# A change to a kernel

A Trainium2 kernel in raw Bass. Each change is traced through the code before it is run; then its result is given, and at the end why.

## The inputs

From the reference program:

~~~python
kernel_name = 'mk_adaln_attn_ffn_d1_seqx_r2_f6b2fd'
~~~

The reference program's inputs, by name, type and shape:

~~~text
x: float32 [8, 512, 512]
itok_B_0_30: int32 [8]
condB_zX: float32 [8]
condB_zY: float32 [8]
condB_zR: float32 [8]
L0_cond_weights: float32 [32, 512, 512]
L0_attn_time_maa_k: float32 [1, 1, 512]
L0_attn_time_maa_v: float32 [1, 1, 512]
L0_attn_time_maa_r: float32 [1, 1, 512]
L0_attn_time_maa_g: float32 [1, 1, 512]
L0_attn_time_decay: float32 [16, 1]
L0_attn_time_faaaa: float32 [16, 1]
L0_attn_Wr: float32 [512, 512]
L0_attn_Wk: float32 [512, 512]
L0_attn_Wv: float32 [512, 512]
L0_attn_Wg: float32 [512, 512]
L0_attn_Wo: float32 [512, 512]
L0_attn_ln_w: float32 [512]
L0_attn_ln_b: float32 [512]
L0_ffn_Wr: float32 [512, 8]
L0_ffn_br: float32 [8]
L0_ffn_W1: float32 [8, 512, 512]
L0_ffn_b1: float32 [8, 512]
L0_ffn_W2: float32 [8, 512, 512]
L0_ffn_b2: float32 [8, 512]
~~~

## The kernel

This version passes the check below. Parts that the changes do not touch are left out, as marked.

~~~python
from contextlib import ExitStack
import numpy as np
import concourse.bass as bass
from concourse import mybir
F32 = mybir.dt.float32
F32R = mybir.dt.float32r
I32 = mybir.dt.int32
ACT = mybir.ActivationFunctionType
ALU = mybir.AluOpType
AX = mybir.AxisListType
P = 128
B, T, D = 8, 512, 512
KT = D // P
H, N = 16, 32
G = P // N
E = 8
CAP = B * T // E
EW = D + 4
META_GATE, META_TOKEN = D, D + 1
# ... lines 20 to 24 left out
C_ID, C_TRI, C_BLK, C_LAG, C_GT, C_Q = (128 * i for i in range(6))
# ... lines 26 to 31 left out
def shape_constants():
# ... lines 33 to 36 left out
    parts = [p == q, p < q, p // N == q // N, np.maximum(q - p - 1, 0), q > p, q + 0 * p,
             P - 1 - p, one * (E - np.arange(E)), one * (CAP * np.arange(E)), B * T + KT * p + r,
             B * T + KT * p + r + 1, B * T + CAP + KT * p + r + 1]
# ... lines 40 to 42 left out
class Step:
    def __init__(self, reg, off):
        self.reg, self.off = reg, off
    def __sub__(self, k):
        return Step(self.reg, self.off - k)
    def __add__(self, k):
        return Step(self.reg, self.off + k)
    def at(self, per, k):
        return self.reg * per + (self.off * per + k)
    def exists(self):
        return not isinstance(self.reg, int) or 0 <= self.reg + self.off < B
    def index(self):
        return self.reg + self.off
def wait(eng, sem, value):
    if isinstance(value, int) and value <= 0:
        return
    eng.wait_ge(sem, value)
def build(nc, x, subj, zxyr, wcond, maa, wproj, wo, decay_heads, decay_rows, bonus, ln_wb, router_w,
          router_b, w1, b1, w2, b2, consts, out):
    slots = nc.dram_tensor("slots", (2 * B * T, EW), F32).ap()
    ctx, attention_memory, experts_memory = ExitStack(), ExitStack(), ExitStack()
    with ctx:
        def sb(name, shape, dt=F32):
            return ctx.enter_context(nc.sbuf_tensor(name, shape, dt))
        def sb_a(name, shape, dt=F32):
            return attention_memory.enter_context(nc.sbuf_tensor(name, shape, dt))
        def sb_e(name, shape, dt=F32):
            return experts_memory.enter_context(nc.sbuf_tensor(name, shape, dt))
        def sem(name):
            return ctx.enter_context(nc.semaphore(name))
# ... lines 73 to 84 left out
        zs = sb("zs", [P, 3, B])
        zq = sb("zq", [P, 2, B])
        rw_sb = sb("rw_sb", [P, KT, E])
        rb_sb = sb("rb_sb", [P, E])
        subj_sb = sb("subj_sb", [1, B], I32)
# ... lines 90 to 93 left out
        trash = sb("trash", [P, KT])
# ... lines 95 to 99 left out
        p_hi = sb_a("p_hi", [P, 4, KT, D], F32R)
        p_lo = sb_a("p_lo", [P, 4, KT, D], F32R)
        wo_sb = sb_a("wo_sb", [P, KT, D])
        with ExitStack() as overlaid:
            xw = overlaid.enter_context(nc.sbuf_tensor("xw", [P, 2, KT, T], F32))
        mix_hi = sb_a("mix_hi", [P, RING, T], F32R)
        mix_lo = sb_a("mix_lo", [P, RING, T], F32R)
        hs = sb_a("hs", [P, KT, T + 1])
        kr = sb_a("kr", [P, 2, KT, T])
        v_sb = sb_a("v_sb", [P, KT, D])
        decay = sb_a("decay", [P, KT, G, P])
        att = sb_a("att", [P, KT, G * P])
        rbd = sb_a("rbd", [P, KT, G, P])
        rdec = sb_a("rdec", [P, 2, KT, P])
        kdec = sb_a("kdec", [P, D])
        state = sb_a("state", [P, 2, KT, P])
        st_new = kdec
        st_old = sb_a("st_old", [P, D])
        mixed = (kdec, st_old)
        zt = sb_a("zt", [P, KT, T])
        yc = sb_a("yc", [P, 2, D])
        sq = sb_a("sq", [P, 2, D])
        x1h = sb_a("x1h", [P, KT + 2, D])
        du = sb_a("du", [P, KT, EW])
        rpow = sb_a("rpow", [P, KT, P])
# ... lines 125 to 130 stand in the diff
        w_hi = sb_e("w_hi", [P, 2, 2, KT, D], F32R)
        sb_e("under_wo_sb", [P, KT, D])
        rows_sb = sb_e("rows_sb", [P, 2, KT * EW])
        w_lo = sb_e("w_lo", [P, 2, 2, KT, D], F32R)
        xt_hi = sb_e("xt_hi", [P, KT, CAP], F32R)
        xt_lo = sb_e("xt_lo", [P, KT, CAP], F32R)
        ht = sb_e("ht", [P, KT, CAP])
        ht_hi = sb_e("ht_hi", [P, KT, CAP], F32R)
        ht_lo = sb_e("ht_lo", [P, KT, CAP], F32R)
        res = sb_e("res", [P, 2, KT, D])
        b2_sb = sb_e("b2_sb", [P, 2, D])
        experts_memory.close()
        bank = [ctx.enter_context(nc.psum_tensor(f"bank{i}", [P, 512], F32)) for i in range(8)]
        LOW, HIGH = bank[:4], bank[4:]
        ident = cst[:, C_ID:C_ID + P]
        tri = cst[:, C_TRI:C_TRI + P]
        blk = cst[:, C_BLK:C_BLK + P]
        s_cst = sem("s_cst")
        s_cst2 = sem("s_cst2")
        s_subj = sem("s_subj")
# ... lines 151 to 154 left out
        s_halo = sem("s_halo")
        s_scat = sem("s_scat")
        s_init = sem("s_init")
# ... lines 158 to 203 left out
        s_ein = [sem(f"s_ein{i}") for i in range(2)]
        s_add = [sem(f"s_add{i}") for i in range(2)]
        s_whi = sem("s_whi")
        s_wlo = sem("s_wlo")
        s_etr = sem("s_etr")
        s_xhi = sem("s_xhi")
        s_xlo = sem("s_xlo")
        s_up = sem("s_up")
        s_relu = sem("s_relu")
        s_hlo = sem("s_hlo")
        s_down = sem("s_down")
        s_b2 = sem("s_b2")
        s_gate = sem("s_gate")
        s_tok = sem("s_tok")
        block = ctx.enter_context(nc.Block())
        N_ZERO = 16 * (E + 2)
        N_TAB = 2 + 2 * H + 3
        n_cst, n_cst2 = 6 * 16, 5 * 16
        def used_wait(eng, b, p, tt):
            if tt < KT - 1:
# ... lines 224 to 229 stand in the diff
        def attention_bodies(eng, body):
            for b in range(2):
                body(Step(0, b))
            with eng.Fori(0, B - 3) as i:
                body(Step(i, 2))
            for b in range(B - 1, B + 2):
                body(Step(0, b))
        def load_weights(sp, t, e):
            n = t.index() * 2 + e
            sp.dma_start(w_raw[:, e, 0, :, :],
                         w1[bass.ds(n, 1)].rearrange("a (k p) f -> p (a k) f", p=P)).then_inc(s_we[e], 16)
            sp.dma_start(w_raw[:, e, 1, :, :],
                         w2[bass.ds(n, 1)].rearrange("a (k p) f -> p (a k) f", p=P)).then_inc(s_we[e], 16)
        def load_rows(sp, t, e):
            n = t.index() * 2 + e
            sp.dma_start(rows_sb[:, e, :],
                         slots[bass.ds(n * CAP, CAP)].rearrange("(p r) c -> p (r c)", r=KT)).then_inc(s_ein[e], 16)
            sp.dma_start(b2_sb[:, e, :], b2[bass.ds(n, 1)].to_broadcast([P, D])).then_inc(s_ein[e], 16)
        @block.sync
        def _(sp):
            sp.dma_start(subj_sb[:], subj).then_inc(s_subj, 16)
            for r in range(KT):
                sp.dma_start(xw[:, 0, r, :], x[0].rearrange("(p r) t -> p r t", r=KT)[:, r, :]).then_inc(s_xw, 16)
# ... lines 253 to 257 left out
            sp.dma_start(zs[:], zxyr.to_broadcast([P, 3, B])).then_inc(s_cst, 16)
            sp.wait_ge(s_subj, 16)
            def load_xw(b):
                s = sp.value_load(subj_sb[0:1, bass.ds(b.index(), 1)], min_val=0, max_val=wcond.shape[0] - 1)
                xs = x[bass.ds(b.index(), 1)].rearrange("a (p r) t -> (a p) r t", r=KT)
                ws = wcond[bass.ds(s, 1)].rearrange("a (p r) t -> (a p) r t", r=KT)
                for r in range(KT):
                    if (b - 1).exists():
                        used_wait(sp, b - 1, PG_, r)
                        sp.dma_start(xw[:, 0, r, :], xs[:, r, :]).then_inc(s_xw, 16)
                    sp.dma_start(xw[:, 1, r, :], ws[:, r, :]).then_inc(s_xw, 16)
# ... lines 269 to 273 left out
            sp.dma_start(trash[:], consts[:, C_TOK:C_TOK + KT]).then_inc(s_cst2, 16)
# ... lines 275 to 279 left out
            def body(b):
                if (b - 1).exists():
# ... lines 282 to 285 left out
                    sp.dma_start(x1h[:, 1:KT + 1, :],
                                 x[bass.ds((b - 1).index(), 1)].rearrange("a (p r) t -> (a p) r t", r=KT)
                                 ).then_inc(s_resid, 16)
                    sp.wait_ge(s_x1, (b - 1).at(4, 4))
                    sp.dma_start(out[bass.ds((b - 1).index() * T, T)].rearrange("(p r) t -> p r t", r=KT),
                                 x1h[:, 1:KT + 1, :]).then_inc(s_store, 16)
                    for lo, hi in ((1, 113), (113, P)):
                        sp.dma_start(x1h[lo:hi, 0, :], x1h[lo - 1:hi - 1, KT, :]).then_inc(s_halo, 16)
                    for lo, hi in ((0, 112), (112, P - 1)):
                        sp.dma_start(x1h[lo:hi, KT + 1, :], x1h[lo + 1:hi + 1, 1, :]).then_inc(s_halo, 16)
                    sp.dma_start(x1h[0:1, 0, :], x1h[0:1, 2, :]).then_inc(s_halo, 16)
                    sp.dma_start(x1h[P - 1:P, KT + 1, :], x1h[P - 1:P, KT - 1, :]).then_inc(s_halo, 16)
# ... lines 298 to 301 left out
            with sp.Fori(0, B - 3) as i:
                body(Step(i, 2))
            for b in range(B - 1, B + 2):
                if b == B:
                    sp.wait_ge(s_proj, 16 * B)
# ... lines 307 to 309 left out
            sp.wait_ge(s_scat, 64 * B + N_ZERO)
# ... lines 311 to 321 left out
            sp.wait_ge(s_store, 16 * B)
        @block.tensor
        def _(pe):
# ... lines 325 to 328 left out
            def cond_tile(b, m, dst):
                if m == 0:
                    pe.wait_ge(s_xw, b.at(128, 128))
                for r in range(KT):
                    last = pe.matmul(dst[:], xw[:, 0, r, m * P:(m + 1) * P], xw[:, 1, r, :], start=r == 0, stop=r == KT - 1)
                last.then_inc(s_cond, 1)
            def project(b, p, banks, free, between=None):
                pe.wait_ge(s_plo, p + 1)
                for tt in range(KT):
                    pe.wait_ge(s_mix, b.at(16, 4 * p + tt + 1))
                    j = (4 * p + tt) % RING
                    for m in range(KT):
                        if tt == 0:
                            free(m)
                        ms = slice(m * P, (m + 1) * P)
                        if p == PV_:
                            operands = (mix_hi[:, j, ms], mix_lo[:, j, ms], p_hi[:, p, tt, :], p_lo[:, p, tt, :])
                        else:
                            operands = (p_hi[:, p, tt, ms], p_lo[:, p, tt, ms], mix_hi[:, j, :], mix_lo[:, j, :])
                        ins = split_product(banks[m][:], *operands, tt == 0, tt == KT - 1)
                        if tt == KT - 1:
# ... lines 350 to 356 stand in the diff
                pe.wait_ge(s_z, b.at(4, 4))
                for r in range(KT):
                    nxt = b + 1
                    if nxt.exists():
                        pe.wait_ge(s_pev, nxt.at(16, 4 * PR_ + r + 1))
                    else:
                        wait(pe, s_sd, b.at(4, 4))
                        wait(pe, s_st, b.at(5, 5))
                    for k in range(KT):
                        last = pe.matmul(LOW[r][:], zt[:, k, r * P:(r + 1) * P], wo_sb[:, k, :],
                                         start=k == 0, stop=k == KT - 1)
                    last.then_inc(s_o, 1)
            def logits(b):
                for k in range(KT):
                    if (b + 2).exists():
                        wait(pe, s_pev, (b + 2).at(16, 4 * PG_ + k + 1))
                    elif (b + 1).exists():
                        pe.wait_ge(s_mask, (b + 1).at(16, 16))
                    else:
                        pe.wait_ge(s_dev, (b - 1).at(4, k + 1))
# ... lines 377 to 383 stand in the diff
                else:
                    pe.wait_ge(s_rt, (b - 1).at(NR, 12))
                pe.wait_ge(s_cst2, n_cst2)
                for k in range(KT):
                    pe.wait_ge(s_dev, b.at(4, k + 1))
                    for r in range(KT):
                        last = pe.matmul(LOW[0][:, r * E:(r + 1) * E], dut[:, k % 2, r * P:(r + 1) * P],
                                         rw_sb[:, k, :], start=k == 0 and r == 0, stop=k == KT - 1,
                                         skip_group_check=True)
                    last.then_inc(s_log, 1)
            def prefix(b):
                pe.wait_ge(s_rt, b.at(NR, 8))
                if (b + 1).exists():
                    pe.wait_ge(s_x1, (b + 1).at(4, 2))
                pe.matmul(LOW[1][:, 0:E], tri, cnt[:], start=True, stop=False, skip_group_check=True)
                pe.matmul(LOW[1][:, E:2 * E], ones[:], cnt[:], start=False, stop=True,
                          skip_group_check=True).then_inc(s_pre, 1)
            def scores(b, c):
                for g in range(KT):
                    if c > 0:
# ... lines 404 to 410 left out
                    pe.matmul(HIGH[g][:], kr[:, 0, g, c * P:(c + 1) * P],
# ... lines 412 to 420 left out
            def k_transpose(b, c):
                bank_of_state(b, c)
                for g in range(KT):
                    last = pe.transpose(LOW[2][:, g * P:(g + 1) * P], kr[:, 0, g, c * P:(c + 1) * P], ident)
# ... lines 425 to 459 left out
            def variance(b, c):
                pe.wait_ge(s_sq, b.at(8, 2 * c + 2))
                pe.matmul(LOW[c % 2][:], blk_mean[:], sq[:, c % 2, :], start=True, stop=True).then_inc(s_var, 1)
# ... lines 463 to 469 left out
            def body(b):
                if b.exists():
# ... lines 472 to 487 left out
                    def last_variance():
                        if (b - 1).exists():
                            variance(b - 1, KT - 1)
                    project(b, PV_, HIGH, free_v, last_variance)
                else:
                    if (b - 1).exists():
                        variance(b - 1, KT - 1)
# ... lines 495 to 499 left out
                if b.exists():
                    project(b, PG_, HIGH, free_g)
# ... lines 502 to 504 left out
                    if (b - 2).exists():
                        prefix(b - 2)
                    return
                for c in range(KT):
                    if c == KT - 1 and (b + 1).exists():
                        cond_bank(b, c)
                        cond_tile(b + 1, c, LOW[3])
                    scores(b, c)
                    if c < KT - 1:
                        k_transpose(b, c)
                    if c > 0:
                        from_scores(b, c - 1)
                    elif (b - 2).exists():
                        prefix(b - 2)
                    if c < KT - 1 and (b + 1).exists():
                        cond_bank(b, c)
                        cond_tile(b + 1, c, LOW[3])
                    if 0 < c < KT - 1:
                        variance(b, c - 1)
                    if c < KT - 1:
# ... lines 525 to 532 stand in the diff
                    pe.wait_ge(s_init, 2)
                cond_tile(Step(0, 0), m, LOW[m])
            attention_bodies(pe, body)
            def e_transpose(t, e, first):
                pe.wait_ge(s_ein[e], t.at(32, 32))
                rows = rows_sb[:, e, :].rearrange("p (r c) -> p r c", r=KT)
                for k in range(KT):
                    if not first:
                        pe.wait_ge(s_relu, t.at(16, 8 * (e - 1) + 2 * k + 2))
                    for r in range(KT):
                        last = pe.transpose(LOW[k][:, r * P:(r + 1) * P], rows[:, r, k * P:(k + 1) * P], ident)
                    last.then_inc(s_etr, 1)
            def e_up(t, e):
                pe.wait_ge(s_wlo, t.at(4, 2 * e + 1))
                pe.wait_ge(s_xlo, t.at(8, 4 * e + 4))
                for k in range(KT):
                    for m in range(KT):
                        ins = split_product(LOW[m][:], w_hi[:, e, 0, k, m * P:(m + 1) * P],
                                            w_lo[:, e, 0, k, m * P:(m + 1) * P], xt_hi[:, k, :], xt_lo[:, k, :],
                                            k == 0, k == KT - 1)
                        if k == KT - 1:
                            ins.then_inc(s_up, 1)
            def e_down(t, e, part, first):
                if part == 0:
                    pe.wait_ge(s_wlo, t.at(4, 2 * e + 2))
                for m in (2 * part, 2 * part + 1):
                    pe.wait_ge(s_hlo, t.at(8, 4 * e + m + 1))
                    for r in range(KT):
                        if m == 0 and not first:
                            pe.wait_ge(s_b2, t.at(8, 4 * (e - 1) + r + 1))
                        ins = split_product(HIGH[r][:], ht_hi[:, m, r * P:(r + 1) * P],
# ... lines 564 to 577 left out
            pe.wait_ge(s_dev, 4 * B)
            pe.wait_ge(s_rt, NR * B)
# ... lines 580 to 585 left out
        def _(act):
# ... lines 587 to 598 left out
            def h_evac(b, m, src):
# ... lines 600 to 602 left out
                act.activation(hs[:, m, 1:T + 1], src[:], ACT.Copy).then_inc(s_hev, 1)
# ... lines 604 to 621 left out
            act.wait_ge(s_init, 2)
# ... lines 623 to 639 left out
                        act.activation(zt[:, m, :].rearrange("p (r q) -> p r q", r=KT),
                                       banks[m][:].rearrange("p (q r) -> p r q", r=KT), ACT.Gelu).then_inc(s_pev, 1)
                    else:
                        o = v_sb[:, m, :] if p == PV_ else kr[:, p - PK_, m, :]
                        act.activation(o, banks[m][:], ACT.Copy).then_inc(s_pev, 1)
            def lap_factor(b, r):
                if r == 0:
                    act.wait_ge(s_x1, b.at(4, 4))
                    after_attention(act, b + 1)
                if r >= 2:
                    act.wait_ge(s_lap, b.at(20, 5 * (r - 2) + 5))
                act.sem_inc(s_act_on, 1)
                act.wait_ge(s_tab, N_TAB)
                act.activation(lq[:, r % 2, :], x1h[:, r + 1, :], ACT.Identity, bias=zq[:, 1, bass.ds(b.index(), 1)],
                               scale=zq[:, 0, bass.ds(b.index(), 1)]).then_inc(s_lq, 1)
            def du_evac(b):
                for k in range(KT):
                    act.wait_ge(s_dtr, b.at(4, k + 1))
                    if k >= 2:
                        act.wait_ge(s_log, b.at(4, k - 1))
# ... lines 660 to 666 stand in the diff
                    mix_high(b, 4)
                if before:
                    deviation(b - 1, KT - 1)
                if now:
                    mix_high(b, 5)
                if before:
                    affine(b - 1, KT - 2)
                if before and not now:
                    affine(b - 1, KT - 1)
                if now:
                    mix_high(b, 6)
                if now and not before:
                    p_high(PR_)
                if now:
                    proj_evac(b, PV_, HIGH)
                    mix_high(b, 7)
                    mix_high(b, 8)
                    mix_high(b, 9)
                if now and not before:
# ... lines 686 to 699 stand in the diff
                    r_spread(b, 0)
                    for t in range(12, 16):
                        mix_high(b, t)
                    proj_evac(b, PG_, HIGH)
                if (b - 2).exists():
# ... lines 705 to 710 stand in the diff
                        for w in range(2):
                            w_high(Step(0, 0), e, w)
                if b.exists():
                    for c in range(KT):
                        v_mix = c == KT - 1 and (b + 1).exists()
                        if v_mix:
                            h_evac(b + 1, c, LOW[3])
                            mix_high(b + 1, 0)
                            mix_high(b + 1, 1)
                        if c >= 2:
                            affine(b, c - 2)
                        if c > 0:
                            squares(b, c - 1)
                        if v_mix:
                            mix_high(b + 1, 2)
                            mix_high(b + 1, 3)
                        if c < KT - 1:
                            r_spread(b, c + 1)
                        if c < KT - 1 and (b + 1).exists():
                            h_evac(b + 1, c, LOW[3])
# ... lines 731 to 760 left out
            def e_relu(t, e, first):
                for m in range(KT):
# ... lines 763 to 767 left out
                    b1_col = b1_sb[:, bass.ds(t.index() * 2 + e, 1), m]
                    act.activation(ht[:, m, :], LOW[m][:], ACT.Relu, bias=b1_col).then_inc(s_relu, 1)
                    act.activation(ht_hi[:, m, :], LOW[m][:], ACT.Relu, bias=b1_col).then_inc(s_relu, 1)
            def pair(t, last):
                for e in range(2):
                    e_relu(t, e, isinstance(t.reg, int) and t.off == 0 and e == 0)
# ... lines 774 to 789 left out
        def _(dve):
            dve.memset(hs[:, :, 0:1], 0.0).then_inc(s_init, 1)
            dve.memset(ones[:], 1.0).then_inc(s_init, 1)
            dve.memset(base[:], 1.0).then_inc(s_init, 1)
            dve.memset(du[:], 0.0).then_inc(s_init, 1)
            dve.memset(eps[:], GN_EPS).then_inc(s_init, 1)
            dve.memset(rbd[:], 0.0).then_inc(s_init, 1)
            dve.wait_ge(s_cst, n_cst)
            dve.tensor_scalar(blk_mean[:], blk, 1.0 / N, None, ALU.mult).then_inc(s_init, 1)
            dve.wait_ge(s_exp, 2)
            dve.tensor_scalar(rate_h[:, 1, :], rate_h[:, 0, :], HUGE_RATE, -1.0, ALU.min, ALU.mult).then_inc(s_tab, 1)
            dve.tensor_scalar(rate_p[:, 1, :], rate_p[:, 0, :], HUGE_RATE, -1.0, ALU.min, ALU.mult).then_inc(s_tab, 1)
            for h in range(H):
                d = decay[:, h // G, h % G, :]
                dve.wait_ge(s_exp, 2 + h + 1)
                dve.tensor_tensor(d, d, cst[:, C_GT:C_GT + P], ALU.mult).then_inc(s_tab, 1)
            for h in range(H):
                d = decay[:, h // G, h % G, :]
                dve.wait_ge(s_tab, 2 + h + 1)
                dve.scalar_tensor_tensor(d, ident, bonus_sb[:, h:h + 1], d, ALU.mult, ALU.add).then_inc(s_tab, 1)
            n_tab = N_TAB - 3
            dve.tensor_scalar(zq[:, 0, :], zs[:, 2, :], -1.0, None, ALU.mult).then_inc(s_tab, 1)
            dve.tensor_tensor(zq[:, 1, :], zs[:, 0, :], zs[:, 1, :], ALU.add).then_inc(s_tab, 1)
            dve.wait_ge(s_tab, n_tab + 2)
            dve.scalar_tensor_tensor(zq[:, 1, :], zq[:, 1, :], -2.0, zs[:, 2, :], ALU.mult, ALU.add).then_inc(s_tab, 1)
            def mixed_tile(b, t):
                p, tt = t // 4, t % 4
                m = mixed[t % 2][:]
                dve.wait_ge(s_diff, b.at(16, t + 1))
                dve.scalar_tensor_tensor(m, m, maa_sb[:, p, tt:tt + 1], hs[:, tt, 1:T + 1],
                                         ALU.mult, ALU.add).then_inc(s_mixed, 1)
            def mixed_low(b, t):
                dve.wait_ge(s_mhi, b.at(16, t + 1))
                dve.tensor_tensor(mix_lo[:, t % RING, :], mixed[t % 2][:], mix_hi[:, t % RING, :].bitcast(F32),
                                  ALU.subtract).then_inc(s_mix, 1)
            def p_low(p):
                dve.wait_ge(s_phi, p + 1)
                dve.tensor_tensor(p_lo[:, p, :, :], p_raw[p], p_hi[:, p, :, :].bitcast(F32),
                                  ALU.subtract).then_inc(s_plo, 1)
            def laplacian(b, r):
                y = x1h[:, r + 1, :]
                s = b.index()
                lhr, lvr, lqr = lh[:, r % 2, :], lv[:, r % 2, :], lq[:, r % 2, :]
                if r == 0:
                    after_attention(dve, b + 1)
                dve.tensor_tensor(lhr[:, 1:D - 1], y[:, 0:D - 2], y[:, 2:D], ALU.add).then_inc(s_lap, 1)
                dve.tensor_scalar(lhr[:, 0:D:D - 1], y[:, 1:D - 1:D - 3], 2.0, None, ALU.mult).then_inc(s_lap, 1)
                dve.wait_ge(s_lq, b.at(4, r + 1))
                dve.tensor_tensor(lqr, lqr, y, ALU.mult).then_inc(s_lap, 1)
                dve.wait_ge(s_lap, b.at(20, 5 * r + 3))
# ... lines 840 to 846 stand in the diff
                for r in range(KT):
                    dve.wait_ge(s_o, b.at(4, r + 1))
                    dve.tensor_tensor(x1h[:, r + 1, :], LOW[r][:], x1h[:, r + 1, :], ALU.add).then_inc(s_x1, 1)
            def bc_e(v):
                return v.unsqueeze(2).to_broadcast([P, KT, E])
            def bc_r(v):
                return v.unsqueeze(1).to_broadcast([P, KT, E])
            def router(b, part):
                n = [8 * part]
                def step(ins):
                    n[0] += 1
                    ins.then_inc(s_rt, 1)
                    return n[0]
                def after(k):
                    dve.wait_ge(s_rt, b.at(NR, k))
                L, S_, X_, EQ, CA, MK, PO, W_ = (lg[:, i, :, :] for i in range(8))
                mx, cm, se, gate, pn, en, keep, slot = (rs[:, i, :] for i in range(8))
                if part == 0:
                    dve.wait_ge(s_log, b.at(4, 4))
                    a = step(dve.tensor_tensor(L, LOW[0][:, 0:KT * E].rearrange("p (r e) -> p r e", r=KT),
                                               bc_r(rb_sb[:]), ALU.add))
                    after(a)
                    a = step(dve.tensor_reduce(mx, L, AX.X, ALU.max))
                    after(a)
                    step(dve.tensor_tensor(S_, L, bc_e(mx), ALU.subtract))
                    a = step(dve.tensor_tensor(EQ, L, bc_e(mx), ALU.is_equal))
                    after(a)
                    a = step(dve.tensor_tensor(CA, EQ, bc_r(cst[:, C_PRI:C_PRI + E]), ALU.mult))
                    after(a)
                    a = step(dve.tensor_reduce(cm, CA, AX.X, ALU.max))
                    after(a)
                    a = step(dve.tensor_tensor(MK, CA, bc_e(cm), ALU.is_equal))
                    after(a)
                    a = step(dve.tensor_reduce(cnt[:], MK.rearrange("p r e -> p e r"), AX.X, ALU.add))
# ... lines 881 to 883 left out
                a = step(dve.tensor_reduce(se, X_, AX.X, ALU.add))
                after(a)
                step(dve.reciprocal(gate, se))
                dve.wait_ge(s_pre, b.at(1, 1))
                step(dve.tensor_tensor(PO[:, 0, :], LOW[1][:, 0:E], base[:], ALU.add))
                after(11)
                a = step(dve.tensor_tensor(base[:], LOW[1][:, E:2 * E], base[:], ALU.add))
                assert a == 12
                for r in range(1, KT):
                    after(a)
                    a = step(dve.tensor_tensor(PO[:, r, :], PO[:, r - 1, :], MK[:, r - 1, :], ALU.add))
                after(a)
                a = step(dve.tensor_tensor(W_, MK, PO, ALU.mult))
                after(a)
                a = step(dve.tensor_reduce(pn, W_, AX.X, ALU.add))
                after(a)
                a = step(dve.tensor_tensor(W_, MK, bc_r(cst[:, C_EOFF:C_EOFF + E]), ALU.mult))
                after(a)
                a = step(dve.tensor_reduce(en, W_, AX.X, ALU.add))
                after(a)
                step(dve.tensor_scalar(keep, pn, float(CAP), None, ALU.is_lt))
                a = step(dve.tensor_tensor(slot, pn, en, ALU.add))
                after(a)
                a = step(dve.tensor_tensor(slot, slot, trash[:], ALU.subtract))
# ... lines 908 to 922 stand in the diff
                if c > 0:
                    dve.wait_ge(s_pv, b.at(16, 4 * (c - 1) + i + 1))
                else:
                    wait(dve, s_pv, b.at(16, i - 3))
                dve.tensor_tensor(att[:, i, :], HIGH[i][:], decay[:, i, :, :].rearrange("p h q -> p (h q)"),
                                  ALU.mult).then_inc(s_mask, 1)
            def k_decay(b, c):
                dve.wait_ge(s_ktr, b.at(3, c + 1))
                wait(dve, s_kv, b.at(3, c))
                dve.tensor_tensor(kdec[:].rearrange("p (h n) -> p h n", n=N), LOW[2][:].rearrange("p (h n) -> p h n", n=N),
                                  kpow[:].unsqueeze(2).to_broadcast([P, H, N]), ALU.mult).then_inc(s_kdec, 1)
            def state_step(b, c):
                dve.wait_ge(s_kv, b.at(3, c + 1))
                new = st_new[:] if c else state[:, 1, :, :].rearrange("p g q -> p (g q)")
                if c == 0:
                    wait(dve, s_inter, b.at(3, 0))
                    wait(dve, s_wst, b.at(2, 0))
                dve.tensor_tensor(new.rearrange("p (g q) -> p g q", g=KT), LOW[2][:].rearrange("p (g q) -> p g q", g=KT),
                                  blk.unsqueeze(1).to_broadcast([P, KT, P]), ALU.mult).then_inc(s_st, 1)
                if c:
                    dve.wait_ge(s_st, b.at(5, 2 * c))
                    dve.wait_ge(s_wst, b.at(2, c))
                    dst = state[:, (c + 1) % 2, :, :].rearrange("p g q -> p (g q)")
                    dve.tensor_tensor(dst, st_new[:], st_old[:], ALU.add).then_inc(s_st, 1)
            def w_low(t, e, w):
                dve.wait_ge(s_whi, t.at(4, 2 * e + w + 1))
                dve.tensor_tensor(w_lo[:, e, w, :, :], w_raw[:, e, w, :, :], w_hi[:, e, w, :, :].bitcast(F32),
                                  ALU.subtract).then_inc(s_wlo, 1)
            def divide(b, c):
                dve.wait_ge(s_sd, b.at(4, c + 1))
                dve.reciprocal(sq[:, c % 2, :], sq[:, c % 2, :]).then_inc(s_nrm, 1)
                dve.wait_ge(s_nrm, b.at(8, 2 * c + 1))
# ... lines 955 to 961 stand in the diff
                    if now:
                        mixed_tile(b, t)
                    if before and t == 5:
# ... lines 965 to 975 stand in the diff
                if before:
# ... lines 977 to 982 stand in the diff
                        for e in range(2):
                            for w in range(2):
                                w_low(Step(0, 0), e, w)
                    return
                for c in range(KT):
                    v_mix = c == KT - 1 and (b + 1).exists()
                    for i in range(G):
                        mask(b, c, i)
                        if i == 0 and c < KT - 1:
                            k_decay(b, c)
                        if v_mix and i == 1:
                            mixed_low(b + 1, 0)
                    if v_mix:
                        mixed_tile(b + 1, 2)
                        mixed_low(b + 1, 1)
                        mixed_tile(b + 1, 3)
                        mixed_low(b + 1, 2)
                        mixed_low(b + 1, 3)
                    if c < KT - 1:
# ... lines 1002 to 1012 left out
            dve.tensor_reduce(vmean[:], wv, AX.X, ALU.add).then_inc(s_wv, 1)
            dve.wait_ge(s_wv, 1)
            dve.tensor_scalar(vmean[:], vmean[:], 1.0 / N, None, ALU.mult).then_inc(s_wv, 1)
# ... lines 1016 to 1023 left out
            def tokens(t, e):
# ... lines 1025 to 1027 left out
                dve.tensor_scalar(tok_f[:, e, :], rows[:, :, META_TOKEN], 0.0, None, ALU.is_equal).then_inc(s_tok, 1)
                dve.wait_ge(s_tok, t.at(8, 4 * e + 1))
                dve.tensor_tensor(tok_f[:, e, :], tok_f[:, e, :],
                                  cst[:, C_TRASH + e * KT:C_TRASH + (e + 1) * KT], ALU.mult).then_inc(s_tok, 1)
                dve.tensor_copy(gate_e[:, e, :], rows[:, :, META_GATE]).then_inc(s_tok, 1)
                dve.wait_ge(s_tok, t.at(8, 4 * e + 3))
                dve.scalar_tensor_tensor(tok_i[:, e, :], tok_f[:, e, :], -1.0, rows[:, :, META_TOKEN], ALU.add,
                                         ALU.add).then_inc(s_tok, 1)
# ... lines 1036 to 1045 left out
            def results(t, e):
                for r in range(KT):
                    dve.wait_ge(s_down, t.at(8, 4 * e + r + 1))
                    dve.tensor_tensor(res[:, e, r, :], HIGH[r][:], b2_sb[:, e, :], ALU.add).then_inc(s_b2, 1)
                for r in range(KT):
                    dve.wait_ge(s_b2, t.at(8, 4 * e + r + 1))
                    dve.tensor_scalar(res[:, e, r, :], res[:, e, r, :], gate_e[:, e, r:r + 1], None,
                                      ALU.mult).then_inc(s_gate, 1)
# ... lines 1054 to 1072 left out
        def _(pool):
            pool.wait_ge(s_cst2, n_cst2)
            pool.wait_ge(s_exp, 2 + H + 1 + KT + 1)
            def difference(b, t):
# ... lines 1077 to 1084 left out
                pool.tensor_tensor(mixed[t % 2][:], hs[:, t % 4, 0:T], hs[:, t % 4, 1:T + 1], ALU.subtract).then_inc(s_diff, 1)
            def vertical(b, r):
                pool.wait_ge(s_halo, b.at(96, 96))
                if r == 0:
                    after_attention(pool, b + 1)
                if r >= 2:
                    pool.wait_ge(s_lap, b.at(20, 5 * (r - 2) + 5))
                pool.tensor_tensor(lv[:, r % 2, :], x1h[:, r, :], x1h[:, r + 2, :], ALU.add).then_inc(s_lv, 1)
            def r_decay(b, c):
                pool.wait_ge(s_pev, b.at(16, 12))
                if c == 1 and (b - 2).exists():
                    pool.wait_ge(s_log, (b - 2).at(4, 4))
                if c >= 3:
                    pool.wait_ge(s_inter, b.at(3, c - 2))
                else:
                    wait(pool, s_inter, b.at(3, 0))
                pool.tensor_tensor(rdec[:, c % 2, :, :], kr[:, 1, :, c * P:(c + 1) * P], rpow[:], ALU.mult).then_inc(s_rdec, 1)
            def state_decay(b, c):
                pool.wait_ge(s_st, b.at(5, 2 * c - 1))
                pool.tensor_tensor(st_old[:].rearrange("p (g q) -> p g q", g=KT), state[:, c % 2, :, :],
                                   wpow[:].unsqueeze(2).to_broadcast([P, KT, P]), ALU.mult).then_inc(s_wst, 1)
            def z_product(b, c):
                pool.wait_ge(s_aff, b.at(16, 4 * c + 4))
                pool.wait_ge(s_pev, b.at(16, 16))
                q = P // KT
                z = zt[:].rearrange("p g (r q) -> p g r q", r=KT)[:, :, :, c * q:(c + 1) * q]
                pool.tensor_tensor(z, yc[:, c % 2, :].rearrange("p (g q r) -> p g r q", g=KT, r=KT), z,
                                   ALU.mult).then_inc(s_z, 1)
            def scatter(b):
                pool.wait_ge(s_rt, b.at(NR, NR))
                pool.sem_inc(s_pool_on, 1)
# ... lines 1116 to 1128 stand in the diff
                    difference(b, 6)
                if before:
                    z_product(b - 1, KT - 2)
                if before and not now:
                    z_product(b - 1, KT - 1)
# ... lines 1134 to 1153 stand in the diff
                    state_decay(b, 1)
                    r_decay(b, 3)
                    z_product(b, 0)
                    state_decay(b, 2)
                    if (b + 1).exists():
                        for t in range(3):
                            difference(b + 1, t)
                    z_product(b, 1)
                    if (b + 1).exists():
                        difference(b + 1, 3)
            for t in range(KT):
                difference(Step(0, 0), t)
            pool.wait_ge(s_init, 6)
            pool.wait_ge(s_wp[4], 16)
            for e in range(E):
                pool.dma_start(slots[e * CAP:(e + 1) * CAP].rearrange("(p r) c -> p r c", r=KT), du[:]).then_inc(s_scat, 16)
            for e in range(2):
                at = B * T + e * CAP
                pool.dma_start(out[at:at + CAP].rearrange("(p r) c -> p r c", r=KT), du[:, :, 0:D]).then_inc(s_scat, 16)
            attention_bodies(pool, body)
            def add_rows(t, e):
                pool.wait_ge(s_tok, t.at(8, 4 * e + 4))
                for r in range(KT):
                    pool.wait_ge(s_gate, t.at(8, 4 * e + r + 1))
                    pool.sem_inc(s_pool_on, 1)
                    pool.wait_ge(s_store, 16 * B)
                    pool.indirect_dma_start(out, bass.IndirectOffsetOnAxis(tok_i[:, e, r:r + 1], 0),
                                            res[:, e, r, :], None, compute_op=ALU.add).then_inc(s_add[e], 16)
# ... lines 1182 to 1186 left out
def kernel(x, itok_B_0_30, condB_zX, condB_zY, condB_zR, L0_cond_weights, L0_attn_time_maa_k, L0_attn_time_maa_v,
# ... lines 1188 to 1192 left out
    def channels(a):
        return np.asarray(a).reshape(KT, P).T
    maas = (L0_attn_time_maa_v, L0_attn_time_maa_k, L0_attn_time_maa_r, L0_attn_time_maa_g)
    projections = (L0_attn_Wv, L0_attn_Wk, L0_attn_Wr, L0_attn_Wg)
    arrays = {
        "x": x,
        "subj": np.asarray(itok_B_0_30).reshape(1, B),
# ... lines 1200 to 1202 left out
        "wproj": np.stack([np.asarray(a).T for a in projections]),
        "wo": np.asarray(L0_attn_Wo).T,
        "decay_heads": np.asarray(L0_attn_time_decay).reshape(1, H),
        "decay_rows": np.repeat(np.asarray(L0_attn_time_decay).reshape(KT, G).T, N, axis=0),
# ... lines 1207 to 1220 left out
    out = nc.dram_tensor("out_rows", (B * T + TRASH_ROWS, D), F32, kind="ExternalOutput").ap()
    build(nc, *args, out)
    result = run_bass_kernel_spmd(nc, [arrays], core_ids=[0])
    return result.results[0]["out_rows"][:B * T].reshape(B, T, D)
~~~

## The check

Each version is built for the chip and then run in the instruction-level simulator with its race detector on. The run must end, and the outputs must be finite and agree with the reference within bounds. A version can fail by a data race, a semaphore race, a deadlock, NaN or inf, wrong values, a read of memory that it has not written, or a refusal by the build. The simulator fills memory that was never written with NaN and refuses most reads of bytes that still belong to an earlier tile.

## Change 1, to the kernel above

~~~diff
--- before.py
+++ after.py
@@ -125,6 +125,7 @@
         lv, lq = att[:, 0:2, :], att[:, 2:4, :]
         lh = rdec[:].rearrange("p c g q -> p c (g q)")
         dut = lh
+        du_last = xw[:].rearrange("p a r t -> p (a r t)")[:, 0:KT * EW].rearrange("p (r c) -> p r c", r=KT)
         p_raw = (att[:], zt[:], x1h[:, 0:KT, :], kr[:, 1, :, :])
         attention_memory.close()
         w_raw = sb_e("w_raw", [P, 2, 2, KT, D])
@@ -224,6 +225,10 @@
                 wait(eng, s_used, b.at(12, 3 * p + tt + 1))
             else:
                 wait(eng, s_proj, b.at(16, 4 * p + 4))
+        def du_of(b):
+            return du_last if is_last(b) else du[:]
+        def is_last(b):
+            return isinstance(b.reg, int) and b.reg + b.off == B - 1
         def after_attention(eng, b):
             if b.exists():
                 eng.wait_ge(s_pv, b.at(16, 16))
@@ -350,7 +355,7 @@
                             ins.then_inc(s_proj, 1)
                     if tt < KT - 1:
                         ins.then_inc(s_used, 1)
-                    if tt == 0 and between:
+                    if tt == 1 and between:
                         between()
             def output_product(b):
                 pe.wait_ge(s_wp[4], 16)
@@ -377,7 +382,7 @@
                     if k == 0:
                         pe.wait_ge(s_lap, b.at(20, 20))
                     for r in range(KT):
-                        last = pe.transpose(HIGH[k][:, r * P:(r + 1) * P], du[:, r, k * P:(k + 1) * P], ident)
+                        last = pe.transpose(HIGH[k][:, r * P:(r + 1) * P], du_of(b)[:, r, k * P:(k + 1) * P], ident)
                     last.then_inc(s_dtr, 1)
                 if (b + 1).exists():
                     pe.wait_ge(s_x1, (b + 1).at(4, 1))
@@ -525,8 +530,11 @@
                         state_product(b, c)
                     if c > 0:
                         from_state(b, c)
+                if is_last(b):
+                    variance(b, KT - 2)
                 from_scores(b, KT - 1)
-                variance(b, KT - 2)
+                if not is_last(b):
+                    variance(b, KT - 2)
             for m in range(KT):
                 if m == 0:
                     pe.wait_ge(s_cst, n_cst)
@@ -660,7 +668,8 @@
                     act.activation(dut[:, k % 2, :], HIGH[k][:], ACT.Copy).then_inc(s_dev, 1)
             def body(b):
                 now, before, last = b.exists(), (b - 1).exists(), (b - 2).exists()
-                if last:
+                lap = last and not is_last(b - 2)
+                if lap:
                     lap_factor(b - 2, 0)
                     lap_factor(b - 2, 1)
                 if now:
@@ -686,14 +695,14 @@
                     p_high(PG_)
                 if now:
                     proj_evac(b, PK_, LOW)
-                if last:
+                if lap:
                     lap_factor(b - 2, 2)
                 if now:
                     mix_high(b, 10)
                     mix_high(b, 11)
                 if before and now:
                     affine(b - 1, KT - 1)
-                if last:
+                if lap:
                     lap_factor(b - 2, 3)
                 if now:
                     proj_evac(b, PR_, LOW)
@@ -705,6 +714,9 @@
                     du_evac(b - 2)
                     act.wait_ge(s_rt, (b - 2).at(NR, 3))
                     act.activation(lg[:, 2, :, :], lg[:, 1, :, :], ACT.Exp).then_inc(s_rex, 1)
+                if is_last(b - 1):
+                    for r in range(KT):
+                        lap_factor(b - 1, r)
                 if not now and not before:
                     act.wait_ge(s_pv, 16 * B)
                     for e in range(2):
@@ -840,7 +852,7 @@
                 dve.scalar_tensor_tensor(lqr, lhr, zs[:, 0, bass.ds(s, 1)], lqr, ALU.mult, ALU.add).then_inc(s_lap, 1)
                 dve.wait_ge(s_lap, b.at(20, 5 * r + 4))
                 dve.wait_ge(s_lv, b.at(4, r + 1))
-                dve.scalar_tensor_tensor(du[:, r, 0:D], lvr, zs[:, 1, bass.ds(s, 1)], lqr, ALU.mult,
+                dve.scalar_tensor_tensor(du_of(b)[:, r, 0:D], lvr, zs[:, 1, bass.ds(s, 1)], lqr, ALU.mult,
                                          ALU.add).then_inc(s_lap, 1)
             def residual(b):
                 dve.wait_ge(s_resid, b.at(16, 16))
@@ -908,15 +920,18 @@
                 after(a)
                 a = step(dve.tensor_tensor(slot, slot, keep, ALU.mult))
                 after(a)
-                dve.wait_ge(s_scat, b.at(64, N_ZERO))
+                if is_last(b):
+                    dve.wait_ge(s_scat, 64 * (B - 1) + N_ZERO)
+                else:
+                    dve.wait_ge(s_scat, b.at(64, N_ZERO))
                 a = step(dve.tensor_tensor(slot_i[:], slot, trash[:], ALU.add))
                 assert a == 24
-                step(dve.tensor_scalar(du[:, :, META_TOKEN], trash[:], 1.0 - B * T, None, ALU.add))
+                step(dve.tensor_scalar(du_of(b)[:, :, META_TOKEN], trash[:], 1.0 - B * T, None, ALU.add))
                 after(25)
                 step(dve.tensor_scalar(trash[:], trash[:], float(T), None, ALU.add))
-                step(dve.tensor_copy(du[:, :, META_GATE], gate))
+                step(dve.tensor_copy(du_of(b)[:, :, META_GATE], gate))
                 for r in range(KT):
-                    step(dve.tensor_scalar(du[:, r, 0:D], du[:, r, 0:D], gate[:, r:r + 1], None, ALU.mult))
+                    step(dve.tensor_scalar(du_of(b)[:, r, 0:D], du_of(b)[:, r, 0:D], gate[:, r:r + 1], None, ALU.mult))
                 assert n[0] == NR
             def mask(b, c, i):
                 dve.wait_ge(s_sc, b.at(16, 4 * c + i + 1))
@@ -955,7 +970,7 @@
                 dve.tensor_tensor(yc[:, c % 2, :], yc[:, c % 2, :], sq[:, c % 2, :], ALU.mult).then_inc(s_nrm, 1)
             def body(b):
                 now, before, last = b.exists(), (b - 1).exists(), (b - 2).exists()
-                if last:
+                if last and not is_last(b - 2):
                     dve.wait_ge(s_halo, (b - 2).at(96, 96))
                     dve.wait_ge(s_scat, (b - 2).at(64, N_ZERO))
                 for t in range(4, 16):
@@ -965,11 +980,11 @@
                         divide(b - 1, KT - 2)
                     if now and not before and t in (7, 10):
                         p_low(PR_ if t == 7 else PG_)
-                    if last and t in (6, 12):
+                    if last and not is_last(b - 2) and t in (6, 12):
                         laplacian(b - 2, 0 if t == 6 else 3)
                     if now:
                         mixed_low(b, t)
-                    if last and t in (7, 11):
+                    if last and not is_last(b - 2) and t in (7, 11):
                         laplacian(b - 2, 1 if t == 7 else 2)
                     if before and t == (9 if now else 5):
                         divide(b - 1, KT - 1)
@@ -977,6 +992,10 @@
                     residual(b - 1)
                 if last:
                     router(b - 2, 0)
+                if is_last(b - 1):
+                    dve.wait_ge(s_halo, 96 * B)
+                    for r in range(KT):
+                        laplacian(b - 1, r)
                 if not now:
                     router(b - 2, 1)
                     if not before:
@@ -1116,13 +1135,14 @@
                 pool.wait_ge(s_scat, N_ZERO)
                 for r in range(KT):
                     pool.indirect_dma_start(slots, bass.IndirectOffsetOnAxis(slot_i[:, r:r + 1], 0),
-                                            du[:, r, :], None).then_inc(s_scat, 16)
+                                            du_of(b)[:, r, :], None).then_inc(s_scat, 16)
             def body(b):
                 now, before, last = b.exists(), (b - 1).exists(), (b - 2).exists()
                 if now:
                     difference(b, 4)
                     difference(b, 5)
-                if last:
+                lap = last and not is_last(b - 2)
+                if lap:
                     vertical(b - 2, 0)
                     vertical(b - 2, 1)
                 if now:
@@ -1134,20 +1154,23 @@
                 if now:
                     for t in (7, 8, 9):
                         difference(b, t)
-                if last:
+                if lap:
                     vertical(b - 2, 2)
                 if now:
                     difference(b, 10)
                     difference(b, 11)
                 if before and now:
                     z_product(b - 1, KT - 1)
-                if last:
+                if lap:
                     vertical(b - 2, 3)
                 if now:
                     for t in range(12, 16):
                         difference(b, t)
                     r_decay(b, 1)
                     r_decay(b, 2)
+                if is_last(b - 1):
+                    for r in range(KT):
+                        vertical(b - 1, r)
                 if last:
                     scatter(b - 2)
                 if now:
~~~

### Trace

1. The hunks, in order.
- `du_last`: a view of `xw`, 4 × 516 = 2064 floats (8256 B) of its 4096.
- `du_of`, `is_last`: select `du_last` for batch 7 only.
- `project`: `between` moves from `tt == 0` to `tt == 1` (LOW[1], s_var).
- `logits`: the transposes read `du_of(b)`.
- PE body: for batch 7, `variance(b, KT - 2)` moves ahead of `from_scores(b, KT - 1)` (LOW[0]).
- ACT: `lap_factor(7, r)` moves from body 9 to body 8, after `du_evac(6)` and the Exp (lq, s_lq).
- DVE: `laplacian(7, r)` moves to body 8, after `router(6, 0)`; the final write goes to `du_of` (lh, s_lap).
- Router: its du accesses go through `du_of`; the s_scat wait is split.
- Pool: `vertical(7, r)` moves to body 8, before `scatter(6)`; the scatter source is `du_of`.

2. Selection. `is_last` needs an integer reg. In the Fori, `Step(i, 2)` has a register, so it is false there. `Step(0, 8) - 1` is `Step(0, 7)`: true. In body 8, `lap` concerns batch 6 and stays on. In body 9, b - 2 is 7 and the old calls are skipped. Each stage of batch 7 therefore runs exactly once, after batch 6's, and s_lq, s_lv and s_lap keep counting in batch order to 32, 32 and 160.

3. The split router wait: `Step(0, 7).at(64, N_ZERO)` is 448 + N_ZERO, and `64 * (B - 1) + N_ZERO` is the same number. No effect.

4. Does `between` at `tt == 1` close a cycle? PE now waits for `s_mix, b.at(16, 2)` before variance(b-1, 3). That count comes from `mixed_low(b + 1, 1)` in the previous body's last chunk on DVE, fed by `mix_high(b + 1, 1)` on ACT and `difference` on Pool, also in the previous body. None of these stands behind divide(b-1, 3), which runs at t == 9. `free(m)` was passed at tt == 0 already. The open groups are in HIGH and variance writes LOW[1]. Closed.

5. Does the earlier variance(7, 2) stall? It waits `s_sq` at 56 + 6. squares(7, 2) is issued by ACT in the c = 3 trip and concerns chunk 2, whose from_scores(7, 2) PE issued in that same trip, earlier. ACT's affine(7, 1) before it needs variance(7, 1), done in PE's c = 2 trip. from_scores(7, 3) is not needed. The target is LOW[0]; the bodies of from_state and from_scores, and so chunk 3's output bank, are left out. s_var keeps its order, since no other variance lies between. No printed line opposes the swap.

6. Body 8 for deadlock. Pool: z_product(7, 3), then vertical(7, 0) waiting s_halo 768, then vertical(7, 2) waiting `s_lap` 145, then scatter(6).
- s_halo 768 comes from SP after s_x1 32, that is residual(7), which waits s_o from the output product, which waits s_z from Pool's earlier z_product.
- s_lap 145 is laplacian(7, 0) on DVE, which needs s_lq 29 and s_lv 29.
- ACT gives s_lq 29 after du_evac(6) and the Exp. Those need logits(6) and router(6, 0), which precede laplacian(7) on DVE.
- ACT's lap_factor(7, 2) likewise waits for s_lap 145.
- laplacian(7) does not need scatter(6), and router(6, 1), which scatter(6) needs, follows laplacian(7) on DVE.
The chain runs out without a loop.

7. The shared scratch. `lh` and `dut` are both `rdec`. Could laplacian(7, 0) write `lh` while PE reads dut of batch 6? router(6, 0) waits `s_log, b.at(4, 4)` = 28 on DVE first, so every dut read is complete. The reverse: du_evac(7) waits s_dtr, from transposes gated by s_lap 160. Safe.
`lq` and `lv` are `att`. `after_attention` for batch 8 waits for nothing: its printed lines hold only the `exists` case. But ACT waits s_x1 32 and Pool waits s_halo, both behind s_o 32; the Trainium skill's TensorE page states that matmuls complete in program order, so batch 7's score and state products, issued before, have finished reading. For batch 6's last reads of lq, du_evac(6) waits s_dtr, hence s_lap 140. For lv, Pool's wait passes through residual(7), which DVE issues after laplacian(6). VectorE is a strict FIFO and `s_x1` is raised when residual(7)'s instructions complete, so laplacian(6) has finished reading by then; logits(6) needs s_lap 140 as well, though its place against output_product(7) is left out, as are the waits before the x1h reload.

8. Same-engine reads in the moved laplacian: it reads x1h after residual(7). The new `dve.wait_ge(s_halo, 96 * B)` depends on SP's wait for s_x1 32, so the residual writes have completed. The instructions inside keep their s_lap waits.

9. `du_last` overlays. `overlaid` closes before mix_hi is allocated, so xw's bytes are those of mix_hi and what follows. RING is left out; with four tiles, mix_hi is 8 KiB and du_last covers it plus 64 B of mix_lo. Their last reader is project(7, PG) on PE, before the output product, and DVE has waited s_o 32 in residual(7). No later xw load comes, as batch 8 does not exist. SP's early load after `s_proj, 16 * B` has left-out targets; if it is w_raw, that is 32 KiB, the extent of p_hi. rows_sb lies over this area when the bases match (w_hi over p_lo, under_wo_sb over wo_sb), and SP waits `s_scat, 64 * B + N_ZERO` before the left-out loads, so the last scatter has read du_last. No race found.

10. Who writes each column of du_last? laplacian writes 0:512 of four rows; router writes META_GATE = 512 and META_TOKEN = 513. `scatter` reads all 516, so columns 514 and 515 are read without a write by the new code. du had them from `dve.memset(du[:], 0.0)`. Are those bytes never-written memory? Row 0's are floats 514 and 515 of xw: x was loaded there by DMA, and mix_hi wrote over it later. So they are written and finite. They still hold mixer data under another tensor's name, though these are static addresses with no release at run time. The data goes to columns 514 and 515 of slots; the transposes read only columns 0:512 (`k * P`), tokens read only META columns. Values are unaffected. Whether the simulator's ownership rule covers a statically overlaid raw tensor is not shown; this is the one open risk.

11. Legality: the view is contiguous F32; the DVE, PE and DMA operands keep their shapes and partitions; 2064 ≤ 4096. No space is added.

12. Weighing. The riskiest new access is scatter(7) reading du_last with its two unset columns; the bytes hold earlier finite data and no later code uses them. The write into xw's bytes closes at `dve.wait_ge(s_o, b.at(4, r + 1))`, the scratch at router(6, 0)'s s_log wait. The forecast is that it passes; the likeliest alternative is a refused read of those two columns.

Verdict before the run: it passes the check (chance of passing: 73 in 100).

### Result

The version read memory that it had not written, or went out of bounds.

~~~text
RuntimeError: Attempt to read data for sbuf tensor xw (id: 36) accessed memory that's potentially conflicting with
  - mix_hi (line 68, 
~~~

## Trying a fix

Step 10 found this fault. The xw read is likely scatter(7) taking 516 columns of `du_last`; 514 and 515 were last written through `mix_hi`, the conflicting tensor named before the message is cut. Its finiteness argument fails because the simulator also checks ownership.

~~~diff
--- before.py
+++ after.py
@@ -927,5 +927,7 @@
                 a = step(dve.tensor_tensor(slot_i[:], slot, trash[:], ALU.add))
                 assert a == 24
-                step(dve.tensor_scalar(du_of(b)[:, :, META_TOKEN], trash[:], 1.0 - B * T, None, ALU.add))
+                step(dve.tensor_scalar(du_of(b)[:, :, META_TOKEN:EW],
+                                       trash[:].unsqueeze(2).to_broadcast([P, KT, EW - META_TOKEN]),
+                                       1.0 - B * T, None, ALU.add))
                 after(25)
                 step(dve.tensor_scalar(trash[:], trash[:], float(T), None, ALU.add))
~~~

The token step now fills columns 513 to 515 in all four rows, before the s_rt count that scatter awaits, so every scattered column is written through its own tensor. Counts and space stay the same. Columns 514 and 515 become token numbers, which no printed reader uses. The broadcast form resembles existing ones; a left-out reader or a second fault hidden behind this read remains the main risk. Chance of passing: 84 in 100.

The patched version passed the check.

The passing run confirms that giving columns 514 and 515 a write through `du_last` cures the fault; the patched version was not run on a chip. The batch-7 overlay and moved stages stay. The price is that the zero padding in `du` becomes token numbers for batches 0 to 6 as well, which the printed expert code ignores. Choosing the wider write only when `is_last(b)` would have kept those zeros.

## Why change 1 failed

The deciding rule is the check's own: most reads of bytes still belonging to an earlier tile are refused, whether or not their contents are used. Before the change, `dve.memset(du[:], 0.0)` had filled the two spare columns of the scattered buffer.

On a chip the failing version would scatter stale mixer data into those columns of `slots`; the printed expert transposes and `tokens` read only columns 0:512, META_GATE and META_TOKEN of the loaded rows, so the printed lines show no harm (not run).

The trace in hindsight. Step 10 found the cause but left it open: "Whether the simulator's ownership rule covers a statically overlaid raw tensor is not shown". The stated check makes no exemption for raw tensors. Finite contents and unused columns were treated as enough.

Step 10 also placed only row 0's pair. Row r's unset floats are 516r + 514 and 516r + 515: 514, 515, 1030, 1031, 1546, 1547, 2062 and 2063. With the four-tile ring assumed in step 9, `mix_hi` would hold 2048 floats, so row 3's pair would fall in `mix_lo`, and the fix's text, which names only `mix_hi`, would be wrong for that row. The patched version covers all four rows.

Step 12 then ranked this refusal as merely the likeliest alternative, though step 10's facts and the stated rule settle it once the last scatter runs.

To carry over. When a buffer is moved onto a dead tensor's bytes, compare the full extent of every read, whole-row DMA included, with what is written through the new name; columns once covered by a one-time memset of the old buffer need a write of their own, unless the read is narrowed to leave them out.
